# A change to a kernel

A Trainium2 kernel in raw Bass. Each change is traced through the code before it is run; then its result is given, and at the end why.

## The inputs

From the reference program:

~~~python
kernel_name = 'mk_decoder_postln_d1_seqx_r4_000eb5'
~~~

The reference program's inputs, by name, type and shape:

~~~text
x: float32 [1, 2048, 256]
ctx_1024: float32 [1, 1601, 256]
L0_attn_Wq: float32 [256, 512]
L0_attn_Wk: float32 [256, 512]
L0_attn_Wv: float32 [256, 512]
L0_attn_Wo: float32 [512, 256]
L0_attn_bo: float32 [256]
L0_xattn_Wq: float32 [256, 256]
L0_xattn_bq: float32 [256]
L0_xattn_Wk: float32 [256, 256]
L0_xattn_bk: float32 [256]
L0_xattn_Wv: float32 [256, 256]
L0_xattn_bv: float32 [256]
L0_xattn_Wo: float32 [256, 256]
L0_xattn_bo: float32 [256]
L0_ffn_gate_w: float32 [16, 256]
L0_ffn_w1: float32 [16, 128, 256]
L0_ffn_w3: float32 [16, 128, 256]
L0_ffn_w2: float32 [16, 256, 128]
L0_ffn_sw1: float32 [128, 256]
L0_ffn_sw3: float32 [128, 256]
L0_ffn_sw2: float32 [256, 128]
~~~

## The kernel

This version passes the check below. Parts that the changes do not touch are left out, as marked.

~~~python
from contextlib import ExitStack
import concourse.bass as bass
from concourse import mybir
F32 = mybir.dt.float32
BF16 = mybir.dt.bfloat16
F32R = mybir.dt.float32r
I32 = mybir.dt.int32
U32 = mybir.dt.uint32
ALU = mybir.AluOpType
ACT = mybir.ActivationFunctionType
X = mybir.AxisListType.X
XY = mybir.AxisListType.XY
P = 128
SEQ, DIM = 2048, 256
# ... lines 15 to 19 left out
DK = DIM // P
# ... lines 21 to 63 left out
SLOT_TILES = (SEQ * TOPK + EXPERTS * (P - 1)) // P
STAGES = CHUNKS - 1
STAGE_OF = (0, 0, 1, 2)
MORE = STAGES - 1
STAGE_TILES = tuple(TPC * STAGE_OF.count(s) for s in range(STAGES))
STAGE_FIRST = tuple(TPC * STAGE_OF.index(s) for s in range(STAGES))
STAGE_HALF = tuple(n // 2 for n in STAGE_TILES)
def full_tiles(tokens):
    return -(-(tokens * TOPK - EXPERTS * (P - 1)) // P)
def most_tiles(tokens):
    return (tokens * TOPK + EXPERTS * (P - 1)) // P
FULL_FIRST = full_tiles(GATE_FIRST * P)
EARLY_TOKENS = STAGE_TILES[0]
EARLY_DONE = max(most_tiles(EARLY_TOKENS * P), FULL_FIRST + EXPERTS)
KNOWN_OWNERS = GATE_FIRST * TOPK
DONE_BEFORE = {0: EARLY_DONE, EARLY_TOKENS: most_tiles(GATE_FIRST * P)}
DONE_BEFORE.update({t: most_tiles((t + 1) * P) for t in range(GATE_FIRST, TILES)})
LISTED = -(-SLOT_TILES // 4) * 4
ROUND = float(2 ** 23)
BELOW = 12
W_GAP = 5
ROW = DIM + 2
def mixed(pattern, shared, expert):
    return [("shared", next(shared)) if kind == "s" else ("expert", next(expert)) for kind in pattern]
_shared, _expert = iter(range(TILES)), iter(range(SLOT_TILES))
LATE = 6
LATE_FIRST = TILES - LATE
WORK = mixed("s" * 4 + "e" * 8 + "se" * 6 + "e" * 65 + "s" * LATE, _shared, _expert)
X_SLOTS = 18
X_SIGNALS = 12
CLEARED = 12
# ... lines 95 to 101 stand in the diff
IDLE_PRODUCTS = 3
EK_RING = 4
XQ_RING = 2
PARTS = ((0, 0), (0, 1), (1, 0))
LOADED_EARLY = 14
PAIR = 2
R3 = -(-(5 * 1024 + DK * KEYS + 3 * DK * DIM) // 8) * 8
def krows(kt):
    return P if kt < KT - 1 else LASTK
def buffer(G):
    return (G + 1) % GROUPS
assert SLOT_TILES <= LISTED <= P and X_SLOTS % Y_SIGNALS == 0 and Y_SLOTS % Y_SIGNALS == 0
assert len(WORK) == TILES + SLOT_TILES and KNOWN_OWNERS % EXPERT_LOAD == 0
assert LASTK > 0 and REST * TPC <= CHUNK and UNITS == PER_STEP * KT
def decoder_layer(nc, a, out):
    with ExitStack() as ctx:
        def sb(name, shape, dt=F32):
            return ctx.enter_context(nc.sbuf_tensor(name, shape, dt))
        def sem(name):
            return ctx.enter_context(nc.semaphore(name))
        kparts_d = nc.dram_tensor("kparts_d", (LEVELS, DIM, KEYS), F32).ap()
        qparts_d = nc.dram_tensor("qparts_d", (LEVELS, DIM, SEQ), F32).ap()
        sorted_d = nc.dram_tensor("sorted_d", (SLOT_TILES * P, ROW), F32).ap()
        given_d = nc.dram_tensor("given_d", (SEQ * TOPK + X_SLOTS * P, DIM), F32).ap()
        order_d = [nc.dram_tensor(f"order_d{n}", (P, 2), I32).ap() for n in range(2)]
        ones_d = nc.dram_tensor("ones_d", (P, P), F32).ap()
        zeros_d = nc.dram_tensor("zeros_d", (P, TILES * EXPERTS), F32).ap()
        max_d = nc.dram_tensor("max_d", (2, VW, P), F32).ap()
        den_d = nc.dram_tensor("den_d", (2, GROUP, CHUNK), F32).ap()
        psum = ctx.enter_context(nc.psum_tensor("psum", [P, 8 * CHUNK], F32))
        def bank(n, w=1):
            return psum[:, n * CHUNK:(n + w) * CHUNK]
# ... lines 134 to 139 left out
        ident = sb("ident", [P, P])
# ... lines 141 to 166 left out
        before = sb("before", [P, P], F32R)
# ... lines 168 to 206 left out
        given = for_experts.enter_context(nc.sbuf_tensor("given", [P, G_SLOTS, TOPK, DIM], F32))
        last_rows = for_experts.enter_context(nc.sbuf_tensor("last_rows", [P, TOPK, TPC, ROW], F32))
        for_experts.close()
        kstack = sb("kstack", [P, C_HEADS // SIDES, KEYS], F32R)
        sb("place_of_vals_and_prob", [P, VALS + 3 * GROUP * CHUNK])
        qstack = sb("qstack", [P, 4, PAIRS, CHUNK], F32R)
        in_attention = ExitStack()
        xT = in_attention.enter_context(nc.sbuf_tensor("xT", [P, DK, SEQ], F32))
        region3 = in_attention.enter_context(nc.sbuf_tensor("region3", [P, R3], F32))
        wq_part = in_attention.enter_context(nc.sbuf_tensor("wq_part", [P, LEVELS, DK, S_HID], F32R))
        xq_part = in_attention.enter_context(nc.sbuf_tensor("xq_part", [P, LEVELS, XQ_RING, DK, P], F32R))
        def r3(at, n):
            return region3[:, at:at + n]
        wq_s, wk_s, wv_s = (r3(1024 * n, 1024).rearrange("p (k n) -> p k n", k=DK) for n in range(3))
        wo_s = r3(3072, 1024).rearrange("p (f n) -> p f n", f=SF)
        fold = r3(4096, 1024).rearrange("p (f n) -> p f n", f=SF)
        ctxT = r3(5120, DK * KEYS).rearrange("p (k n) -> p k n", k=DK)
        wq_c, wk_c, wv_c = (r3(5120 + DK * KEYS + 512 * n, 512).rearrange("p (k n) -> p k n", k=DK)
                            for n in range(3))
        qexp, qnorm, qsT = (r3(1024 * n, 2 * S_HID).rearrange("p (b n) -> p b n", b=2) for n in range(1, 4))
        resid = r3(5120 + DK * KEYS + 512, 2 * DIM).rearrange("p (b n) -> p b n", b=2)
        in_attention.close()
        proj = sb("proj", [P, TPC, DIM])
        num_c = sb("num_c", [P, DK, CHUNK])
        den_c = sb("den_c", [P, DK, CHUNK])
        x2T = sb("x2T", [P, DK, CHUNK])
        attended = sb("attended", [P, TPC, P])
        w_shared = sb("w_shared", [P, W_PARTS, DIM])
        x_in = sb("x_in", [P, X_SLOTS, ROW])
        xT_in = sb("xT_in", [P, 3, DIM])
# ... lines 237 to 243 stand in the diff
        over = sb("over", [P, 2 * STAGE_TILES[0], EXPERTS])
        order_row = sb("order_row", [P, 2, LISTED, 2], I32)
        last_of, part_of_last, match, missing, kept = (
            sb(name, [P, EXPERTS]) for name in ("last_of", "part_of_last", "match", "missing", "kept"))
        order_work = sb("order_work", [P, 16])
        needed, base = (sb(name, [P, TPC + 1, EXPERTS]) for name in ("needed", "base"))
        opened_now, late_ends, step_up, step_from, late_to, ups = (
            sb(name, [P, TPC, EXPERTS]) for name in ("opened_now", "late_ends", "step_up", "step_from", "late_to", "ups"))
        less_missing = sb("less_missing", [P, EXPERTS])
        tiles_of, ends, start, count, reach = (
            sb(name, [P, EXPERTS]) for name in ("tiles_of", "ends", "start", "count", "reach"))
        room, more_ends, jump = (sb(name, [P, MORE, EXPERTS]) for name in ("room", "more_ends", "jump"))
        def sems(*names):
            return [sem(n) for n in names]
        ld_xT = sems(*(f"ld_xT{n}" for n in range(CHUNKS)))
        ld_wk, ld_w, ld_x, ld_ctx, ld_bias, idle_ready = sems("ld_wk", "ld_w", "ld_x", "ld_ctx", "ld_bias", "idle_ready")
        (consts_ready, zeros_ready, x_biased, kT_ready, kmax_ready, k_exp, xk_ready, xk_copied, ekT_ready,
         ek_copied, ctx_ready, ctx_copied, fold_ready, fold_copied) = sems(
            "consts_ready", "zeros_ready", "x_biased", "kT_ready", "kmax_ready", "k_exp", "xk_ready",
            "xk_copied", "ekT_ready", "ek_copied", "ctx_ready", "ctx_copied", "fold_ready", "fold_copied")
        rounded, key_split, x_split, ek_split = sems("rounded", "key_split", "x_split", "ek_split")
        kc_ready, kc_copied, k_split, k_written, k_stacked, vc_ready, vc_copied, vals_ready, ones_written = sems(
            "kc_ready", "kc_copied", "k_split", "k_written", "k_stacked", "vc_ready", "vc_copied", "vals_ready",
            "ones_written")
        zeros_written, k_cleared, q_cleared, k_rest = sems("zeros_written", "k_cleared", "q_cleared", "k_rest")
        (q_ready, q_max, q_exp, qn_ready, qT_ready, qT_copied, y_ready, y_read, b_var, b_rstd,
         x1_ready, x1T_ready, x1T_copied, qp_ready, qf_copied, q_split) = sems(
            "q_ready", "q_max", "q_exp", "qn_ready", "qT_ready", "qT_copied", "y_ready", "y_read",
            "b_var", "b_rstd", "x1_ready", "x1T_ready", "x1T_copied", "qp_ready", "qf_copied", "q_split")
        q_written = sems(*(f"q_written{f}" for f in range(DK)))
# ... lines 274 to 293 left out
        (xT_ready, xT_copied, h_ready, tanh_ready, silu_ready, act_ready, actT_ready, actT_copied,
         y_done, y_copied, shared_added, combined, d_var, d_rstd, out_ready, out_written) = sems(
            "xT_ready", "xT_copied", "h_ready", "tanh_ready", "silu_ready", "act_ready", "actT_ready", "actT_copied",
# ... lines 297 to 326 left out
        LAST_GROUP = KT * (CHUNKS * GROUPS - 1)
        WIDE_FROM = STEP_SLOT[LAST_GROUP]
        WIDE_RING = tuple((WIDE_FROM + k) % 3 for k in range(3)) + (4, 5, 6, 7)
        assert units_until(LAST_GROUP - 3) == CHUNKS * GROUPS * UNITS
        def ring(n):
            if n < WIDE_FROM:
                return bank(n % 3)
            return bank(WIDE_RING[(n - WIDE_FROM) % len(WIDE_RING)])
        def emptied(s, j):
            return slot(s, j) + 1
        def extra_slot(what, arg):
            step = next(k for k, v in EXTRA.items() if v == (what, arg))
            return slot(step, GROUP)
        def unit_bank(u):
            if u < ONE_PAIR:
                return 6
            return (0 if u < UNITS else 4, 6)[u % 2]
        def vals_bank(t):
            return (2 if t < 5 else 6) + t % 2
        def vals_at(i):
            return [t for t in (2 * i + 1, 2 * i + 2) if t < KT]
        def queries_at(i):
            c, f = divmod(i - QUERIES_AT, TPC)
            return [(c, f)] if 0 <= c < CHUNKS and f < DK else []
        def units_at(i):
            return [2 * (i - FIRST_UNIT_AT) + n for n in range(2)] if i >= FIRST_UNIT_AT else [None, None]
        LAST = {1: (("proj", 0), ("proj", 1)), 6: (("x2T", 0), ("x2T", 1)), 7: (("logits", 0),), 11: (("rank", 0),)}
        IN_TURN = []
        for i in range(-AHEAD, len(WORK) + BEHIND):
            IN_TURN.extend(LAST.get(i, ()))
            if i + AHEAD < len(WORK):
# ... lines 358 to 363 stand in the diff
            return sum(kind == "expert" for kind, _ in WORK[:i])
        COMBINE_AT = {66 + 2 * t: t for t in range(TILES - 1)}
        STATS_AT, INVERT_VARIANCE_AT, NORMED_AT = {}, {}, {}
        for i, t in COMBINE_AT.items():
            if t < LATE_FIRST:
                STATS_AT[i + 1] = t
                if t % PAIR == 0:
                    INVERT_VARIANCE_AT[i + 4] = t
                NORMED_AT.setdefault(i + 5, []).append(t)
# ... lines 373 to 383 stand in the diff
            for k in range(TOPK * STAGE_TILES[stage]):
                SORT_AT.setdefault(first + int(pace * k), []).append((stage, *divmod(k, STAGE_TILES[stage])))
        assert sum(len(rows) for rows in SORT_AT.values()) == GATE_FIRST * TOPK and max(SORT_AT) < STEPS
        LOADS_AT = {}
        for G, places in ((13, ((4, 0), (5, 1), (10, 2), (11, 3))),
                          (14, ((4, 4), (5, 5), (6, 6), (8, 7), (10, 12), (11, 13), (12, 14))),
                          (15, ((1, 15), (4, 8), (5, 9), (8, 10), (9, 11)))):
            for kt, e in places:
                LOADS_AT[KT * G + kt] = e
        CLEARS = [(at, min(CLEARED, SLOT_TILES - at)) for at in range(0, SLOT_TILES, CLEARED)]
        KEY_ORDER = [(0, 0), (1, 0), (0, 1), (0, 2), (0, 3), (1, 1), (1, 2), (1, 3)] + [
            (f, n) for f in range(2, SF) for n in range(CHUNKS)]
        SPLIT_ORDER = (1, 2, 3, 0)
        ROUNDED_Q = 1 + len(SPLIT_ORDER) + 1
        def unit(u):
            G, v = divmod(u, UNITS)
            if v >= TPC * PAIRS * MAIN:
                return G, v - TPC * PAIRS * MAIN, None, MAIN
            qt, rest = divmod(v, PAIRS * MAIN)
            return (G, rest // MAIN, qt, rest % MAIN)
        def stack_keys(queue, f, side):
            half = slice(C_HEADS // SIDES // DK * f, C_HEADS // SIDES // DK * (f + 1))
            for b in range(SPLIT):
                row = HALF * side + C_DH * b
                queue.dma_start(kstack[row:row + C_DH, half, :].bitcast(F32),
                                kparts_d[K_LEVEL[b], f * P:(f + 1) * P, :].rearrange("(h s d) n -> s d h n", s=SIDES, d=C_DH)[side]
                                ).then_inc((k_stacked, k_rest)[f], 16)
        @block.sync
        def _(sp):
            for n in range(CHUNKS):
                sp.dma_start(xT[:, :, n * CHUNK:(n + 1) * CHUNK],
# ... lines 415 to 552 left out
            def load_tile(i):
                kind, v = WORK[i]
                if kind == "expert":
# ... lines 556 to 614 left out
            for i in range(-X_AHEAD, len(WORK) + BEHIND):
                if LOADED_EARLY <= i + X_AHEAD < len(WORK):
# ... lines 617 to 621 left out
                for t in NORMED_AT.get(i - 1, ()):
# ... lines 623 to 632 left out
        def _(pool):
# ... lines 634 to 639 left out
            link(pool.memset(ident[:, :], 0.0))
            link(pool.memset(half_neg[:, :], -0.5))
            pool.affine_select(out=ident[:, :], in_=ident[:, :], compare_op=ALU.not_equal, fill=1.0,
# ... lines 643 to 713 left out
            def give(i):
                kind, v = WORK[i]
                if kind == "expert":
                    pool.wait_ge(y_copied, v + 1)
                    if v >= Y_SIGNALS:
                        pool.wait_ge(y_stored[v % Y_SIGNALS], 16 * (v // Y_SIGNALS))
                    pool.indirect_dma_start(
                        out=given_d[:, :],
                        out_offset=bass.IndirectOffsetOnAxis(
                            ap=x_in[:, v % X_SLOTS, DIM:DIM + 1].bitcast(I32), axis=0),
                        in_=y_out[:, v % Y_SLOTS, :], in_offset=None).then_inc(y_stored[v % Y_SIGNALS], 16)
# ... lines 725 to 785 left out
                c, at = divmod(s, CHUNK_STEPS)
                if at == 2 * KT + 9:
                    divide(c, 0)
                if at == 9 and c >= 1:
                    divide(c - 1, 1)
                if 1 <= c < CHUNKS - 1:
                    for t in range(TPC):
                        if at == PROJ_AT[t] + 1:
                            add_attention(c - 1, t)
                    if at == 27:
                        inverse_deviation(c_var, c_rstd, c - 1, TPC)
                    if at == 28:
                        normalise(c - 1)
                if c == CHUNKS - 1 and at == 18:
                    inverse_deviation(c_var, c_rstd, c - 1, TPC)
                if s in SORT_AT:
                    if s == min(SORT_AT):
                        pool.wait_ge(sorted_cleared, 16 * len(CLEARS))
                    pool.wait_ge(ring_full, slot(s, 0) + 1)
                    for row in SORT_AT[s]:
                        sort_row(*row)
                if s == CHUNK_STEPS * (CHUNKS - 1) + 45:
                    write_order(0)
            for i in range(-AHEAD, len(WORK) + BEHIND):
                if i == -AHEAD:
                    mark_last_rows()
                if 4 <= i < 4 + TOPK:
                    copy_last_rows(i - 4)
                if i == 42:
                    write_order(1)
                if i == 2:
# ... lines 817 to 824 stand in the diff
                inverse_variance(t)
        @block.scalar
        def _(act):
            act.dma_start(wk_s, a["L0_attn_Wk"].rearrange("(k p) n -> p k n", p=P)).then_inc(ld_wk, 16)
            act.wait_ge(ld_wk, 16)
            act.activation(wk_part[:, 0, :, :], wk_s, ACT.Copy).then_inc(rounded, 1)
            for n in SPLIT_ORDER:
                act.wait_ge(ld_xT[n], 16)
                act.activation(xT_part[:, 0, :, n * CHUNK:(n + 1) * CHUNK], xT[:, :, n * CHUNK:(n + 1) * CHUNK],
                               ACT.Copy).then_inc(rounded, 1)
            for f in range(SF):
                act.wait_ge(kmax_ready, f + 1)
                act.activation(ekT[:, f, :], bank(4 * (f % 2), 4), ACT.Exp, bias=nkmax[:, f:f + 1],
                               accum_out=ksum[:, f:f + 1]).then_inc(k_exp, 1)
            act.wait_ge(ld_w, 16 * 6)
            act.activation(wq_part[:, 0, :, :], wq_s, ACT.Copy).then_inc(rounded, 1)
            act.activation(xq_part[:, 0, :, :, :], xT[:, :, 0:XQ_RING * P].rearrange("p k (t n) -> p t k n", t=XQ_RING),
                           ACT.Copy).then_inc(rounded, 1)
            for t in range(TILES):
                act.wait_ge(ekT_ready, t + 1)
                act.activation(ek_part[:, 0, t % EK_RING, :], bank(4 + t % 2), ACT.Copy).then_inc(ek_copied, 1)
            act.wait_ge(xk_ready, 1)
            for k in range(DK):
                act.activation(xk[:, k, :], bank(6 + k), ACT.Copy).then_inc(xk_copied, 1)
            act.wait_ge(ld_bias, 16 * 7)
            def copy_keys(f):
                act.wait_ge(kc_ready, f + 1)
                act.activation(kf[:, f, :], psum[:, 4 * f * CHUNK:4 * f * CHUNK + KEYS], ACT.Identity,
                               bias=bk_c[:, f:f + 1]).then_inc(kc_copied, 1)
            def copy_values(t):
                r = krows(t)
                act.wait_ge(vc_ready, t + 1)
                act.activation(vals[0:r, :, t, :, 0:C_DH],
                               bank(vals_bank(t))[0:r, 0:DIM].rearrange("p (g h d) -> p g h d", g=GROUPS, h=GROUP),
                               ACT.Copy).then_inc(vc_copied, 1)
            copy_keys(0)
            for i in range(FRONT):
# ... lines 862 to 879 left out
                if i < TILES:
# ... lines 881 to 888 left out
                    if i + XQ_RING < TILES:
                        t = i + XQ_RING
                        act.activation(xq_part[:, 0, t % XQ_RING, :, :], xT[:, :, t * P:(t + 1) * P], ACT.Copy).then_inc(rounded, 1)
# ... lines 892 to 894 left out
                if 0 <= t < TILES:
                    act.wait_ge(x1T_ready, t + 1)
                    act.activation(xT[:, :, t * P:(t + 1) * P],
                                   bank(4)[:, 0:DK * P].rearrange("p (k n) -> p k n", k=DK),
                                   ACT.Copy).then_inc(x1T_copied, 1)
                t = i - TURN_Q
                if 0 <= t < TILES:
# ... lines 902 to 904 left out
                    act.activation(qsT[:, t % 2, :], bank(2), ACT.Copy).then_inc(qT_copied, 1)
            def copy_num(G):
# ... lines 907 to 910 left out
                act.activation(numT[:, :], bank(NUM_BANK), ACT.Copy).then_inc(num_copied, 1)
            def copy_proj(c, t, n):
# ... lines 913 to 915 left out
                act.activation(proj[:, t, :], ring(n)[:, 0:DIM], ACT.Copy).then_inc(ring_read, 1)
            def copy_x2T(c, k, n):
# ... lines 918 to 920 left out
                act.activation(x2T[:, k, :], ring(n), ACT.Copy).then_inc(ring_read, 1)
            def copy_logits(c, half, n):
                act.wait_ge(ring_full, n + 1)
                at = TPC * c + 2 * half
                act.activation(logits[:, at:at + 2, :].rearrange("p t e -> p (t e)"),
                               ring(n)[:, 0:2 * EXPERTS], ACT.Copy).then_inc(ring_read, 1)
            def copy_rank(stage, n):
# ... lines 928 to 931 left out
                act.activation(rank[:, 0:w, :].rearrange("p t e -> p (t e)"),
                               ring(n)[:, 0:w * EXPERTS], ACT.Copy).then_inc(ring_read, 1)
            def exp_gate(c):
                act.wait_ge(gate_centred, c + 1)
                act.activation(gate_work[:, TPC * c:TPC * (c + 1), :], gate_work[:, TPC * c:TPC * (c + 1), :],
                               ACT.Exp).then_inc(gate_exp, 1)
            def copy_attended():
                act.wait_ge(attn_turned, 1)
                act.activation(attnT[HALF:P, DK - 1, :], bank(NUM_BANK)[HALF:P, :], ACT.Copy).then_inc(last_attn_ready, 1)
            def last_x2T(k):
                act.wait_ge(x2T_ready, k + 1)
                act.activation(x2T[:, k, :], turn_bank("x2T", k), ACT.Copy).then_inc(x2T_copied, 1)
            def last_logits():
                act.wait_ge(logits_ready, 1)
                act.activation(logits[:, GATE_FIRST:TILES, :].rearrange("p t e -> p (t e)"),
                               turn_bank("logits", 0)[:, 0:TPC * EXPERTS], ACT.Copy).then_inc(logits_copied, 1)
            def last_rank():
                act.wait_ge(rank_ready, 1)
                act.wait_ge(slots_ready, STAGES - 1)
                act.activation(rank[:, 0:2 * TPC, :].rearrange("p t e -> p (t e)"),
                               turn_bank("rank", 0)[:, 0:2 * TPC * EXPERTS], ACT.Copy).then_inc(rank_copied, 1)
            def copy_rows(i):
                act.wait_ge(xT_ready, i + 1)
                act.activation(xT_in[:, i % 3, :], turn_bank("tile", i)[:, 0:DIM], ACT.Copy).then_inc(xT_copied, 1)
            def silu(i):
                act.wait_ge(h_ready, i + 1)
                act.activation(silu_h[:, i % 2, :], bank(6 + i % 2)[:, 0:HID], ACT.Silu).then_inc(tanh_ready, 1)
            def tanh(i):
                act.wait_ge(h_ready, i + 1)
                if i >= 2:
                    act.wait_ge(silu_ready, i - 1)
# ... lines 963 to 969 stand in the diff
                    act.wait_ge(y_done, i + 1)
                    if v >= Y_SLOTS:
                        act.wait_ge(y_stored[v % Y_SIGNALS], 16 * ((v - Y_SLOTS) // Y_SIGNALS + 1))
                    act.activation(y_out[:, v % Y_SLOTS, :], bank(2 + i % 2)[:, 0:DIM], ACT.Copy,
                                   scale=x_in[:, v % X_SLOTS, DIM + 1:DIM + 2]).then_inc(y_copied, 1)
            for s in range(STEPS):
                G, kt = divmod(s, KT)
                c, at = divmod(s, CHUNK_STEPS)
                rows_of = krows(kt)
                if s == 1:
                    act.wait_ge(q_split, DK * CHUNKS)
                if s == 2:
                    for f in range(DK):
                        act.wait_ge(q_written[f], 16 * CHUNKS)
                if s >= 3:
                    act.wait_ge(pv_done, s - 2)
                for j in range(GROUP):
                    if j == (2 if s >= LAST_GROUP else 1):
                        if kt == 1 and G >= 1:
                            copy_num(G - 1)
                    n = slot(s, j)
                    act.wait_ge(ring_full, n + 1)
                    act.activation(prob[0:rows_of, s % 3, j, :], ring(n)[0:rows_of], ACT.Exp).then_inc(ring_read, 1)
                what, arg = EXTRA.get(s, (None, None))
                n = slot(s, GROUP)
                if what == "proj":
                    copy_proj(*arg, n)
                elif what == "x2T":
                    copy_x2T(*arg, n)
                elif what == "logits":
                    copy_logits(*arg, n)
                elif what == "rank":
                    copy_rank(arg[1], n)
                if c >= 1 and at == (26 if c == CHUNKS - 1 else 39):
                    exp_gate(c - 1)
            copy_num(CHUNKS * GROUPS - 1)
            for i in range(-AHEAD, len(WORK) + BEHIND):
                if i == 0:
                    copy_attended()
                for what, k in LAST.get(i, ()):
                    if what == "x2T":
                        last_x2T(k)
                    elif what == "logits":
                        last_logits()
                    elif what == "rank":
                        last_rank()
                if i == 8:
                    exp_gate(CHUNKS - 1)
                if i + 3 < len(WORK):
                    copy_rows(i + 3)
                if 0 <= i + 1 < WHOLE_SILU:
                    tanh(i + 1)
                elif WHOLE_SILU <= i + 1 < len(WORK):
# ... lines 1023 to 1030 stand in the diff
            for n in range(IDLE_PRODUCTS):
                pe.matmul(bank(7), attnT[:, 0, 0:P], attnT[:, 0, :], start=True, stop=True)
            pe.wait_ge(ld_wk, 16)
            for f, n in KEY_ORDER:
                if f >= 2 and n == 0:
                    pe.wait_ge(k_exp, f - 1)
                columns = slice(n * CHUNK, (n + 1) * CHUNK)
                if f < 2 and n == 0:
                    pe.wait_ge(ld_xT[n], 16)
                    for k in range(DK):
                        mm = pe.matmul(bank(4 * (f % 2) + n), wk_s[:, k, f * P:(f + 1) * P],
                                       xT[:, k, columns], start=(k == 0), stop=(k == DK - 1))
                else:
                    pe.wait_ge(key_split, SPLIT_ORDER.index(n) + 2)
                    for k in range(DK):
                        for m, (w_level, x_level) in enumerate(PARTS):
                            mm = pe.matmul(bank(4 * (f % 2) + n), wk_part[:, w_level, k, f * P:(f + 1) * P],
                                           xT_part[:, x_level, k, columns], start=(k == 0 and m == 0),
                                           stop=(k == DK - 1 and m == len(PARTS) - 1))
                mm.then_inc(kT_ready, 1)
            def cross_keys(f, n):
                at, w = n * CHUNK, min(CHUNK, KEYS - n * CHUNK)
                for k in range(DK):
                    mm = pe.matmul(bank(4 * f + n)[:, 0:w], wk_c[:, k, f * P:(f + 1) * P],
                                   ctxT[:, k, at:at + w], start=(k == 0), stop=(k == DK - 1))
                return mm
            pe.wait_ge(consts_ready, 1)
            pe.wait_ge(ld_ctx, 16 * 2)
            pe.wait_ge(k_exp, 3)
            for n in range(PIECES):
                mm = cross_keys(0, n)
            mm.then_inc(kc_ready, 1)
            pe.wait_ge(ld_x, 16)
            for t in range(TILES + 2):
                if t < TILES:
# ... lines 1066 to 1068 left out
                    for f in range(SF):
                        mm = pe.transpose(bank(4 + t % 2)[:, f * P:(f + 1) * P], ekT[:, f, t * P:(t + 1) * P],
                                          ident[:, :])
# ... lines 1072 to 1152 left out
            for i in range(FRONT):
# ... lines 1154 to 1170 left out
                if 0 <= t < TILES:
# ... lines 1172 to 1176 left out
                    for k in range(DK):
                        mm = pe.transpose(bank(4)[:, k * P:(k + 1) * P], x_sb[:, t, k * P:(k + 1) * P], ident[:, :])
# ... lines 1179 to 1182 left out
                if 0 <= t < TILES:
# ... lines 1184 to 1188 left out
                    for f in range(SF):
                        mm = pe.transpose(bank(2)[:, f * P:(f + 1) * P],
                                          qnorm[:, t % 2, f * P:(f + 1) * P], ident[:, :])
# ... lines 1192 to 1251 left out
            def turn_x2(c, k, n):
                pe.wait_ge(x2_ready, TPC * (c + 1))
                ring_free(n)
                for t in range(TPC):
                    mm = pe.transpose(ring(n)[:, t * P:(t + 1) * P],
                                      x_sb[:, TPC * c + t, k * P:(k + 1) * P], ident[:, :])
# ... lines 1258 to 1293 left out
            def turn_num():
                pe.wait_ge(num_copied, CHUNKS * GROUPS)
                for t in range(TPC):
                    mm = pe.transpose(bank(2)[:, t * P:(t + 1) * P], numT[:, t * P:(t + 1) * P], ident[:, :])
                mm.then_inc(num_turned, 1)
            def turn_attended():
                pe.wait_ge(rows_divided, 1)
                for t in range(TPC):
                    mm = pe.transpose(bank(NUM_BANK)[:, t * P:(t + 1) * P], attended[:, t, :], ident[:, :])
# ... lines 1303 to 1313 left out
            def last_x2(k):
                pe.wait_ge(x2_ready, TILES)
                for t in range(TPC):
                    mm = pe.transpose(turn_bank("x2T", k)[:, t * P:(t + 1) * P],
                                      x_sb[:, GATE_FIRST + t, k * P:(k + 1) * P], ident[:, :])
# ... lines 1319 to 1342 left out
            def turn_rows(i):
                kind, v = WORK[i]
                turn_free("tile", i)
                if kind == "expert":
# ... lines 1347 to 1351 left out
                for k in range(DK):
                    mm = pe.transpose(turn_bank("tile", i)[:, k * P:(k + 1) * P], rows[:, k * P:(k + 1) * P], ident[:, :])
                mm.then_inc(xT_ready, 1)
            owners = {}
            def load_owners(v):
                n, known = min(EXPERT_LOAD, SLOT_TILES - v), int(v >= KNOWN_OWNERS)
                pe.wait_ge(order_in, 16 * (known + 1))
                _, got = nc.values_load_multi_w_load_instructions(
                    order_row[0:1, known, v:v + n, 0], engines=[mybir.EngineType.PE], min_val=0,
                    max_val=W_PARTS * (EXPERTS + W_GAP - 1),
                    skip_runtime_bounds_check_because="a count of experts, cut off at the last one")
                for k in range(n):
                    owners[v + k] = got[k]
            def part_of(kind, v, n):
                if kind == "shared":
                    return w_shared[:, n, :]
                return w_all[:, bass.ds(owners[v] + n, 1), :].rearrange("p o n -> p (o n)")
            def inner(i):
                kind, v = WORK[i]
                if kind == "shared":
                    pe.wait_ge(ld_ws, 16 * 3)
                else:
                    if v % EXPERT_LOAD == 0:
                        load_owners(v)
                    if v == 0:
                        for part in range(EXPERTS // 4):
                            pe.wait_ge(ld_we[part], 16 * 3 * 4)
                if i >= 2:
                    pe.wait_ge(act_ready, i - 1)
                pe.wait_ge(xT_copied, i + 1)
                for k in range(DK):
                    mm = pe.matmul(bank(6 + i % 2)[:, 0:2 * HID], xT_in[:, i % 3, k * P:(k + 1) * P],
                                   part_of(kind, v, k), start=(k == 0), stop=(k == DK - 1))
                mm.then_inc(h_ready, 1)
            def turn_act(i):
# ... lines 1387 to 1393 stand in the diff
                if i >= 2:
                    if WORK[i - 2][0] == "expert":
# ... lines 1396 to 1402 stand in the diff
                n = slot(s, GROUP)
                if what == "proj":
                    out_proj(*arg, n)
                elif what == "x2T":
                    turn_x2(*arg, n)
                elif what == "logits":
                    gate_logits(*arg, n)
                elif what == "rank":
                    ring_free(n)
                    ranks(arg[1], ring(n)).then_inc(ring_full, 1)
            for u in range(UNITS_IN_LOOP, units_until(-1)):
                max_unit(u)
            pe.wait_ge(vals_ready, KT)
            pe.wait_ge(y_read, TILES)
            pe.wait_ge(max_read, UNITS)
            for s in range(LAST_GROUP):
                units = list(range(units_until(s - 1), units_until(s)))
                if s >= 2:
                    weigh(s - 2, 0)
                for u in units[0:1]:
                    max_unit(u)
                scores(s, 0)
                scores(s, 1)
                if s >= 2:
                    weigh(s - 2, 1)
                for u in units[1:]:
                    max_unit(u)
                scores(s, 2)
                scores(s, 3)
                behind_scores(s)
            for s in range(LAST_GROUP, STEPS):
                for j in range(GROUP):
                    scores(s, j)
                if s - 2 < LAST_GROUP:
                    weigh(s - 2, 0)
                    weigh(s - 2, 1)
                else:
                    weigh_whole(s - 2)
            for s in (STEPS - 2, STEPS - 1):
                weigh_whole(s)
            pe.wait_ge(max_read, CHUNKS * GROUPS * UNITS)
            for i in range(-AHEAD, len(WORK) + BEHIND):
                if i == 0:
                    turn_attended()
                for what, k in LAST.get(i, ()):
                    turn_free(what, k)
                    if what == "proj":
                        last_proj(k)
                    elif what == "x2T":
                        last_x2(k)
                    elif what == "logits":
                        last_logits()
                    elif what == "rank":
                        last_ranks()
                if i + 3 < len(WORK):
                    turn_rows(i + 3)
                if i == -2:
                    turn_num()
                if 0 <= i + 1 < len(WORK):
                    inner(i + 1)
                if i == 1:
# ... lines 1464 to 1471 stand in the diff
            def link(ins):
                n[0] += 1
                ins.then_inc(vec_step, 1)
                dve.wait_ge(vec_step, n[0])
            dve.memset(attnT[:, 0, :], 0.0).then_inc(idle_ready, 1)
            def split_xT(n):
                columns = slice(n * CHUNK, (n + 1) * CHUNK)
                dve.wait_ge(rounded, SPLIT_ORDER.index(n) + 2)
                dve.tensor_tensor(xT_part[:, 1, :, columns], xT[:, :, columns], xT_part[:, 0, :, columns].bitcast(F32),
                                  ALU.subtract).then_inc(key_split, 1)
            dve.wait_ge(rounded, 1)
            dve.tensor_tensor(wk_part[:, 1, :, :], wk_s, wk_part[:, 0, :, :].bitcast(F32), ALU.subtract).then_inc(key_split, 1)
            for piece in SPLIT_ORDER[:3]:
                split_xT(piece)
            for f in range(SF):
                for piece in range(CHUNKS):
                    dve.wait_ge(kT_ready, KEY_ORDER.index((f, piece)) + 1)
                    ins = dve.tensor_reduce(small[:, CHUNKS * f + piece:CHUNKS * f + piece + 1], bank(4 * (f % 2) + piece), X, ALU.max)
                link(ins)
                dve.tensor_reduce(nkmax[:, f:f + 1], small[:, CHUNKS * f:CHUNKS * (f + 1)], X, ALU.max,
                                  negate=True).then_inc(kmax_ready, 1)
                if f == 0:
                    split_xT(SPLIT_ORDER[3])
            dve.wait_ge(k_exp, SF)
            link(dve.reciprocal(krec[:, :], ksum[:, :]))
            for t in range(TILES):
                dve.wait_ge(ek_copied, t + 1)
                dve.tensor_tensor(ek_part[:, 1, t % EK_RING, :], bank(4 + t % 2), ek_part[:, 0, t % EK_RING, :].bitcast(F32),
                                  ALU.subtract).then_inc(ek_split, 1)
            dve.wait_ge(ctx_ready, 1)
            dve.wait_ge(zeros_ready, 1)
# ... lines 1503 to 1830 left out
            def activate(i):
# ... lines 1832 to 1839 left out
                if i >= 2:
                    dve.wait_ge(actT_ready, i - 1)
                dve.scalar_tensor_tensor(out=act_h[:, i % 2, :], in0=silu_h[:, i % 2, :],
                                         scalar=1.0 if i < WHOLE_SILU else 2.0,
                                         in1=h[:, P:2 * P], op0=ALU.mult, op1=ALU.mult).then_inc(act_ready, 1)
            def add_shared(i):
                kind, t = WORK[i]
                if kind == "shared":
                    dve.wait_ge(y_done, i + 1)
                    if t >= LATE_FIRST:
                        dve.wait_ge(combined, t + 1)
                    dve.scalar_tensor_tensor(out=sums[:, t, :], in0=bank(2 + i % 2)[:, 0:DIM], scalar=0.5,
                                             in1=x_sb[:, t, :] if t < LATE_FIRST else sums[:, t, :],
                                             op0=ALU.mult, op1=ALU.add).then_inc(shared_added, 1)
# ... lines 1854 to 1937 left out
                        order_tiles()
                        owners_by_count()
                        place_owners()
                        prepare_last()
            for i in range(-AHEAD, len(WORK) + BEHIND):
                if i == -AHEAD:
                    divide_before_last()
                if i == -1:
                    divide_rows()
                if i == 1:
                    for pair in range(TPC // PAIR):
                        add_last_attention(pair)
                if i in (1, 2):
                    for k in range(PAIR):
                        attended_stats(CHUNKS - 1, PAIR * (i - 1) + k)
                if i == 2:
                    add_eps(c_var)
                if i == 7:
                    gate_centre(CHUNKS - 1)
                if i == 8:
                    gate_softmax(CHUNKS - 1)
                    gate_top(CHUNKS - 1)
                if i == 9:
                    gate_which(CHUNKS - 1)
                    gate_hot(CHUNKS - 1)
                if i == 10:
                    gate_chosen(CHUNKS - 1)
                    gate_share(CHUNKS - 1)
                if i == 11:
                    open_last()
                if i == 12:
# ... lines 1969 to 1976 stand in the diff
                    dve.wait_ge(order_written, 16)
                    owners_by_count()
                if i == 26:
                    late_owners()
                if i == 28:
                    place_owners()
                for t in NORMED_AT.get(i, ()):
                    give_out(t)
                if i in STATS_AT:
                    sum_stats(STATS_AT[i])
                if i in COMBINE_AT:
                    add_given(COMBINE_AT[i])
            add_given(TILES - 1)
            add_shared(len(WORK) - 1)
            sum_stats(TILES - 1)
            give_out(TILES - 2)
            give_out(TILES - 1)
def _launch_arrays(i):
    import numpy as np
    def arr(x):
        return np.ascontiguousarray(x)
    n = {k: np.asarray(v) for k, v in i.items()}
    out = {
        "x": arr(n["x"][0]), "xT": arr(n["x"][0].T), "ctxT": arr(n["ctx_1024"][0].T),
        "bq2": arr(n["L0_xattn_bq"].reshape(DK, P).T), "bk2": arr(n["L0_xattn_bk"].reshape(DK, P).T),
        "gateT": arr(n["L0_ffn_gate_w"].T),
        "w1T": arr(n["L0_ffn_w1"].transpose(2, 0, 1)), "w3T": arr(n["L0_ffn_w3"].transpose(2, 0, 1)),
        "w2T": arr(n["L0_ffn_w2"].transpose(2, 0, 1)),
        "sw1T": arr(n["L0_ffn_sw1"].T), "sw3T": arr(n["L0_ffn_sw3"].T), "sw2T": arr(n["L0_ffn_sw2"].T),
    }
    for k in ("L0_attn_Wq", "L0_attn_Wk", "L0_attn_Wv", "L0_attn_Wo", "L0_attn_bo", "L0_xattn_Wq",
# ... lines 2008 to 2010 left out
def kernel(**inputs):
# ... lines 2012 to 2017 left out
    aps = {k: nc.dram_tensor(f"in_{k}", v.shape, mybir.dt.from_np(v.dtype), kind="ExternalInput").ap()
           for k, v in given.items()}
    out = nc.dram_tensor("out_dram", (SEQ, DIM), F32, kind="ExternalOutput").ap()
# ... lines 2021 to 2023 left out
~~~

## The check

Each version is built for the chip and then run in the instruction-level simulator with its race detector on. The run must end, and the outputs must be finite and agree with the reference within bounds. A version can fail by a data race, a semaphore race, a deadlock, NaN or inf, wrong values, a read of memory that it has not written, or a refusal by the build. The simulator fills memory that was never written with NaN and refuses most reads of bytes that still belong to an earlier tile.

## Change 1, to the kernel above

~~~diff
--- before.py
+++ after.py
@@ -95,7 +95,8 @@
 Y_SLOTS = 12
 Y_SIGNALS = 6
 G_SLOTS = 4
-AHEAD, BEHIND = 3, 3
+AHEAD, BEHIND = 3, 4
+ACT_SLOTS = 3
 WHOLE_SILU = 10
 X_AHEAD = 8
 EXPERT_LOAD = 4
@@ -237,7 +238,7 @@
         tanh_h = sb("tanh_h", [P, 2, HID])
         silu_h = sb("silu_h", [P, 2, HID])
         act_h = sb("act_h", [P, 2, HID])
-        actT = sb("actT", [P, 2, P])
+        actT = sb("actT", [P, ACT_SLOTS, P])
         y_out = sb("y_out", [P, Y_SLOTS, DIM])
         one_hot = sb("one_hot", [P, STAGE_TILES[0], TOPK, EXPERTS])
         rank = sb("rank", [P, STAGE_TILES[0] + 1, EXPERTS])
@@ -358,6 +359,9 @@
                 IN_TURN.append(("tile", i + AHEAD))
         def turn_bank(what, k):
             return bank(4 + IN_TURN.index((what, k)) % 2)
+        def turned_act(i):
+            n = i % ACT_SLOTS
+            return bank(n % 2)[:, n // 2 * P:n // 2 * P + P]
         def shared_until(i):
             return sum(kind == "shared" for kind, _ in WORK[:i])
         def experts_until(i):
@@ -373,11 +377,11 @@
             else:
                 i = len(WORK) - TILES + t
                 assert WORK[i] == ("shared", t)
-                STATS_AT[i + 3] = t
+                STATS_AT[i + 4] = t
                 if t < TILES - PAIR:
                     if t % PAIR == 1:
-                        INVERT_VARIANCE_AT[i + 4] = t - 1
-                        NORMED_AT[i + 5] = [t - 1, t]
+                        INVERT_VARIANCE_AT[i + 5] = t - 1
+                        NORMED_AT[i + 6] = [t - 1, t]
         SCATTER_AT = {14 + k: divmod(k, TPC) for k in range(TOPK * TPC)}
         SORT_AT = {}
         for stage, first, pace in ((0, 166, 0.8), (1, 196, 0.75)):
@@ -817,8 +821,8 @@
                     inverse_deviation(c_var, c_rstd, CHUNKS - 1, TPC)
                 if i in SCATTER_AT:
                     sort_row(STAGES - 1, *SCATTER_AT[i])
-                if 0 <= i - 3 < len(WORK):
-                    give(i - 3)
+                if 0 <= i - 4 < len(WORK):
+                    give(i - 4)
                 if i in INVERT_VARIANCE_AT:
                     inverse_variance(INVERT_VARIANCE_AT[i])
             for t in range(TILES - PAIR, TILES):
@@ -963,7 +967,7 @@
                 act.activation(tanh_h[:, i % 2, :], bank(6 + i % 2)[:, 0:HID], ACT.Tanh, scale=0.5).then_inc(tanh_ready, 1)
             def copy_act(i):
                 act.wait_ge(actT_ready, i + 1)
-                act.activation(actT[:, i % 2, :], bank(i % 2)[:, 0:P], ACT.Copy).then_inc(actT_copied, 1)
+                act.activation(actT[:, i % ACT_SLOTS, :], turned_act(i), ACT.Copy).then_inc(actT_copied, 1)
             def take_out(i):
                 kind, v = WORK[i]
                 if kind == "expert":
@@ -1023,8 +1027,8 @@
                     silu(i + 1)
                 if 0 <= i - 1 < len(WORK):
                     copy_act(i - 1)
-                if 0 <= i - 2 < len(WORK):
-                    take_out(i - 2)
+                if 0 <= i - 3 < len(WORK):
+                    take_out(i - 3)
         @block.tensor
         def _(pe):
             pe.wait_ge(idle_ready, 1)
@@ -1387,7 +1391,7 @@
                 pe.wait_ge(act_ready, i + 1)
                 if i >= 2:
                     pe.wait_ge(actT_copied, i - 1)
-                pe.transpose(bank(i % 2)[:, 0:P], act_h[:, i % 2, :], ident[:, :]).then_inc(actT_ready, 1)
+                pe.transpose(turned_act(i), act_h[:, i % 2, :], ident[:, :]).then_inc(actT_ready, 1)
             def outer(i):
                 kind, v = WORK[i]
                 pe.wait_ge(actT_copied, i + 1)
@@ -1396,7 +1400,7 @@
                         pe.wait_ge(y_copied, experts_until(i - 1))
                     else:
                         pe.wait_ge(shared_added, shared_until(i - 1))
-                pe.matmul(bank(2 + i % 2)[:, 0:DIM], actT[:, i % 2, :], part_of(kind, v, DK),
+                pe.matmul(bank(2 + i % 2)[:, 0:DIM], actT[:, i % ACT_SLOTS, :], part_of(kind, v, DK),
                           start=True, stop=True).then_inc(y_done, 1)
             def behind_scores(s):
                 what, arg = EXTRA.get(s, (None, None))
@@ -1464,8 +1468,8 @@
                     pe.wait_ge(ring_read, slot(STEPS, 0))
                 if 0 <= i - 1 < len(WORK):
                     turn_act(i - 1)
-                if 0 <= i - 2 < len(WORK):
-                    outer(i - 2)
+                if 0 <= i - 3 < len(WORK):
+                    outer(i - 3)
         @block.vector
         def _(dve):
             n = [0]
@@ -1969,8 +1973,8 @@
                     slots_last()
                 if 0 <= i + 1 < len(WORK):
                     activate(i + 1)
-                if 0 <= i - 2 < len(WORK) - 1:
-                    add_shared(i - 2)
+                if 0 <= i - 3 < len(WORK) - 1:
+                    add_shared(i - 3)
                 if i == 3:
                     normalise(CHUNKS - 1, c_rstd, x2_ready)
                 if i == 24:
~~~

### Trace

1. Hunks in order.
- Constants: BEHIND goes from 3 to 4, and ACT_SLOTS = 3 is new.
- `actT`: 2 slots become 3 in SBUF, 512 bytes more per partition.
- `turned_act(i)` is new: PSUM banks 0 and 1, column offset 0 or 128.
- STATS_AT, INVERT_VARIANCE_AT and NORMED_AT for late shared tiles move one trip later.
- Pool: `give(i - 4)` instead of `i - 3`.
- ScalarE: `copy_act` reads `turned_act(i)` and writes `actT` slot i % 3; `take_out(i - 3)` instead of `i - 2`.
- TensorE: `turn_act` writes `turned_act(i)`; `outer` reads slot i % 3 and is called with `i - 3`.
- VectorE: `add_shared(i - 3)` instead of `i - 2`.

2. Can a third `actT` slot be overwritten while `outer` reads it? At trip i, `copy_act(i - 1)` writes slot (i - 1) % 3, last used by work i - 4. It waits `act.wait_ge(actT_ready, i + 1)` with its own argument, so on the transpose of work i - 1 in TensorE trip i. `outer(i - 4)` was issued in TensorE trip i - 1, before it. The Trainium skill's TensorE page states that matmuls start and complete in program order. For work 3 over slot 0, `outer(0)` is in trip 3 and `turn_act(3)` in trip 4. The slot is safe, and `outer` waits `actT_copied >= i + 1` before reading.

3. Where do the transposes land?
- work 0: n = 0, bank 0, columns 0:128
- work 1: n = 1, bank 1, columns 0:128
- work 2: n = 2, bank 0, columns 128:256
- work 3: n = 0, bank 0, columns 0:128
- work 4: bank 1
- work 5: bank 0, upper columns
- work 6: bank 0, lower columns

All slices lie inside a 512-column bank, so bounds and operand kinds are legal. But works 2 and 3, 5 and 6, and so on are neighbours in one bank, where the old `bank(i % 2)` always alternated.

4. Is `turn_act(3)` ordered after `copy_act(2)`? The writer waits `pe.wait_ge(act_ready, i + 1)`, value 4, and `pe.wait_ge(actT_copied, i - 1)`, value 2. The second covers the copies of works 0 and 1. The copy of work 2 is the third increment and is not awaited. So TensorE may write bank 0, columns 0:128, while ScalarE reads bank 0, columns 128:256, on all 128 partitions.

5. Does some other wait close it indirectly? TensorE trip 4 runs `turn_rows(7)`, `inner(5)`, `turn_act(3)`. ScalarE trip 3 runs `copy_rows(6)`, `tanh(4)`, `copy_act(2)`, `take_out(0)`.
- `inner(5)` waits `xT_copied >= 6`, met by `copy_rows(5)` in ScalarE trip 2, and `act_ready >= 4`.
- `act_ready >= 4` means `activate(3)`. It depends on the silu and tanh work of tile 3 in ScalarE trip 2; its printed wait is only on `actT_ready`. Lines 1832 to 1839 are left out.
- `outer(0)` in TensorE trip 3 waits `actT_copied >= 1` only. In the old version, `outer(1)` there waited for 2.
- The body of `turn_free` is left out. By `turn_bank`, tile 7's bank parity concerns an earlier tile or LAST item, whose copy comes from banks 4 and 5.

No printed wait names the third `actT_copied`.

6. A middle trip, to avoid LAST items: i = 52 on TensorE, `turn_act(51)`, where 51 % 3 = 0. It is in bank 0, and work 50 (n = 2) is there too. The wait is `actT_copied >= 50`, which is `copy_act(49)`. `copy_act(50)` is in ScalarE trip 51. `inner(53)` needs `xT_copied >= 54`, `copy_rows(53)` in ScalarE trip 50. The tile two turns before tile 55 is also tile 53, again trip 50. `act_ready >= 52` is `activate(51)`, needing ScalarE's trip 50. The preceding `outer(49)` waits `actT_copied >= 50` and, work 47 being an expert, `y_copied >= experts_until(48)`, so `take_out(47)` in ScalarE trip 50. All reach only trip 50, so `copy_act(50)` stays free to overlap `turn_act(51)`.

7. Are disjoint columns a defence? The Trainium skill's PSUM page says a TensorE write and a ScalarE read in the same bank and quadrant collide even at disjoint columns, are not arbitrated, and need a guard by bank and quadrant. This is therefore a real conflict, recurring every third work item.

8. Remaining places. `y` banks stay i % 2: `outer(i)` waits for the y of i - 2, from `y_copied` or `shared_added`. Those readers run one trip before the `outer` that needs them, so no cycle appears there. `act_h` keeps two slots, and `activate(i)` waits `actT_ready >= i - 1`, so work i - 2 has been transposed.

9. Tail. WORK has 95 items, and the loops now end at i = 98. `outer(94)` and `take_out` reach work 91 + 3 at trip 97, and `give(94)` at 98. The late shared tile 14 is work 93: `add_shared(93)` runs at trip 96 and its stats at 97. The combine of tile 14 at trip 94 precedes that addition. Work 94 is added after the loop. The order holds.

10. Pool's later `give` keeps its wait `y_copied >= v + 1`. The growth of 512 bytes is small, and the total cannot be formed from the printed lines.

11. Weighing: slot rotation, tail and accumulation order hold. What stands is `turn_act(i)` for i = 3, 6, 9 and on, against `copy_act(i - 1)` in bank 0, with the wait one copy short. The values themselves are in disjoint columns, so wrong values are a less likely first report than the race detector. The forecast is a PSUM bank conflict reported as a data race. The residual doubt is how the detector treats disjoint columns and what the omitted waits add.

Verdict before the run: it fails with a data race (chance of passing: 9 in 100).

### Result

The version failed with a data race.

~~~text
PsumBankConflict: PSUM bank conflict (core 0): PE WRITE(psum) and the earlier Activation READ(psum) both use PSUM bank 0, partitions 0-31, and nothing orders them: the earlier instruction is Activation instruction #1134 and engine PE is only synchronized with Activation instructions through #1131.
Prior Instruction I-4885 : ACT Activation wait:S[actT_ready]>=3 out=[dt.float32@actT_set+256:[[384, 128], [1, 128]]] in=[dt.float32@psum_set+128:[[4096, 128], [1, 128]], 0, 1, 0] func=ActivationFunctionType.Copy  update:S[actT_copied]++1
Current Instruction I-11762 :  PE Matmult wait:S[actT_copied]>=2 out=[dt.float32@psum_set:[[4096, 128], [1, 128]]] in=[dt.float32@ident_set:[[128, 128], [1, 128]], dt.float32@act_h_set+128:[[256, 128], [1, 128]]] start_tensor_calc=True stop_tensor_calc=True is_transpose=True tile_size=(128, 128) tile_position=(0, 0)  update:S[actT_ready]++1
~~~

## Trying a fix

Steps 4 and 6 found this fault: PE's transpose of work 3 waits `actT_copied` >= 2, while Activation #1134 copies work 2 from PSUM bank 0 at column 128. A repair must alternate banks again; `turned_act` alone does so and keeps the three `actT` slots and the later `outer`.

~~~diff
--- before.py
+++ after.py
@@ -361,6 +361,5 @@
             return bank(4 + IN_TURN.index((what, k)) % 2)
         def turned_act(i):
-            n = i % ACT_SLOTS
-            return bank(n % 2)[:, n // 2 * P:n // 2 * P + P]
+            return bank(i % 2)[:, 0:P]
         def shared_until(i):
             return sum(kind == "shared" for kind, _ in WORK[:i])
~~~

Works i and i - 2 now share a bank, and the existing wait for `i - 1` copies covers exactly that pair; neighbours use different banks. SBUF slot `i % ACT_SLOTS` stays protected, since the awaited transpose follows `outer(i - 3)` in TensorE order. No count or space grows. The risk left is a fault hidden behind the first one: a left-out wait in `load_tile`, `sum_stats` or the stores tuned to the old distance, or the longer tail. The printed trips leave room there. Chance of passing: 84 in 100.

The patched version passed the check.

The run shows that the conflict is gone once works 2 and 3 use different banks, and that the later `outer` and the longer tail hold under the check; it was not run on a chip. The patch cures the fault and gives up only the third PSUM place. "A repair must alternate banks again" is false: raising the wait of `turn_act` to `i` copies would also order the pair. That the left-out lines of `load_tile` and `sum_stats` suit the new distance rests on this run and not on the printed code.

## Why change 1 failed

The deciding rule is in the Trainium skill's PSUM page: a TensorE write and a ScalarE read in one bank and quadrant collide even at disjoint columns. Before the change, `bank(i % 2)` made work i - 2 the last user of work i's bank, and the wait covered its copy. The hardware does not arbitrate; reads can return wrong data. A chip would be exposed whenever the two overlap (not run).

The trace in hindsight. Steps 3 and 4 decided it, and both hold. The result settles two open doubts: disjoint columns are reported, and no left-out wait orders the pair.

Step 6 is false at "The preceding `outer(49)`": in trip 52 `turn_act(51)` comes first, and the preceding one is `outer(48)`, waiting `actT_copied >= 49`. The missing order remains.

Step 8 is false at "Those readers run one trip before": `outer(i)` runs in trip i + 3, `take_out(i - 2)` and `add_shared(i - 2)` in trip i + 1, two trips earlier.

Step 5 is too wide at "No printed wait names the third `actT_copied`": `turn_act(4)` and `outer(2)` wait for 3, but both run in TensorE trip 5, after `turn_act(3)`. It is also false at "the silu and tanh work of tile 3 in ScalarE trip 2": by the printed branches, ScalarE calls only `tanh(3)` there, since 3 is below `WHOLE_SILU`. Neither changes the forecast.

To carry over. When the places of a PSUM ring change, list which earlier item last used each bank and quadrant, not each column slice, and check that the writer's wait count, or some other order, covers that item's copy.
